# A change to a kernel

A Trainium2 kernel in Tile for eight cores. Each change is traced through the code before it is run; then its result is given, and at the end why.

## The inputs

From the reference program:

~~~python
kernel_name = 'mk_seq_preln_d1_jaxref_r8_7dae99'
_drawn_inputs = setup_float32
def setup_float32(seed: int=0):
    np.random.seed(seed)
    _w = jnp.asarray
    def _L0_attn_setup():
        import jax, jax.numpy as jnp
        import numpy as np
        import math
        DIM_EMB = 128
        DIM_QK = 128
        DIM_V = 128
        NORM_FACT = 1.0 / math.sqrt(DIM_EMB)
        key = jax.random.key(0)
        k0, k1, k2, k3 = jax.random.split(key, 4)
        x = jax.random.normal(k0, (4, 512, DIM_EMB), dtype=jnp.float32)
        s = 1.0 / math.sqrt(DIM_EMB)
        Wq = jax.random.uniform(k1, (DIM_QK, DIM_EMB), jnp.float32, -s, s)
        Wk = jax.random.uniform(k2, (DIM_QK, DIM_EMB), jnp.float32, -s, s)
        Wv = jax.random.uniform(k3, (DIM_V, DIM_EMB), jnp.float32, -s, s)
        return {'x': x, 'Wq': Wq, 'Wk': Wk, 'Wv': Wv}
    _L0_attn_in = _L0_attn_setup()
    def _L0_ffn_setup():
        import jax, jax.numpy as jnp
        import numpy as np
        B, S, D, E = (4, 256, 128, 8)
        H = 2 * D
        key = jax.random.key(0)
        ks = jax.random.split(key, 7)
        s_d = 1.0 / np.sqrt(D)
        s_h = 1.0 / np.sqrt(H)
        return {'x': jax.random.normal(ks[0], (B, S, D), dtype=jnp.float32), 'w_router': jax.random.normal(ks[1], (D, E), dtype=jnp.float32) * s_d, 'b_router': jnp.zeros((E,), dtype=jnp.float32), 'w1': jax.random.normal(ks[2], (E, D, H), dtype=jnp.float32) * s_d, 'b1': jnp.zeros((E, H), dtype=jnp.float32), 'w2': jax.random.normal(ks[3], (E, H, D), dtype=jnp.float32) * s_h, 'b2': jnp.zeros((E, D), dtype=jnp.float32)}
    _L0_ffn_in = _L0_ffn_setup()
    _d = {'L0_attn_x': _L0_attn_in['x'], 'L0_attn_Wq': _L0_attn_in['Wq'], 'L0_attn_Wk': _L0_attn_in['Wk'], 'L0_attn_Wv': _L0_attn_in['Wv'], 'L0_ffn_w_router': _L0_ffn_in['w_router'], 'L0_ffn_b_router': _L0_ffn_in['b_router'], 'L0_ffn_w1': _L0_ffn_in['w1'], 'L0_ffn_b1': _L0_ffn_in['b1'], 'L0_ffn_w2': _L0_ffn_in['w2'], 'L0_ffn_b2': _L0_ffn_in['b2']}
    _x0 = _d['L0_attn_x']
    _d['L0_attn_x'] = jax.random.normal(jax.random.fold_in(jax.random.key(0), 1), (4, 1024, 128), dtype=_x0.dtype)
    del _x0
    return _d
def setup_float32(seed=0):
    import zlib
    import numpy as np
    out = dict(_drawn_inputs(seed))
    spreads = {'L0_ffn_b_router': (0.0, 0.1), 'L0_ffn_b1': (0.0, 0.305), 'L0_ffn_b2': (0.0, 0.1)}
    factors = {}
    for name, (base, spread) in spreads.items():
        noise = np.random.default_rng([zlib.crc32(name.encode()), seed]).standard_normal(out[name].shape)
        drawn = base * np.exp(spread * noise) if base else spread * noise
        out[name] = jnp.asarray(drawn.astype(out[name].dtype))
    for name, factor in factors.items():
        out[name] = (out[name] * factor).astype(out[name].dtype)
    return out
def setup_inputs():
    return {k: jnp.asarray(v).astype(jnp.bfloat16) for k, v in setup_float32(0).items()}
~~~

## The kernel

This version passes the check below.

~~~python
import math
import concourse.bass as bass
from concourse import mybir
from concourse.kernels.custom_comms.operand import get_peer_info
from concourse.libnrt import PhysicalAddress, logical_to_physical_core_id
BF = mybir.dt.bfloat16
F32 = mybir.dt.float32
ACTF = mybir.ActivationFunctionType
ALU = mybir.AluOpType
AX = mybir.AxisListType
EPS = 1e-5
BIG = 1e30
I32 = mybir.dt.int32
PM = (5, 0)
NP = max(PM)
LO = min(PM)
GATED = {(0, 5), (1, 3), (1, 4), (1, 5)}
G0, G1 = 3, 6
ENG = (mybir.EngineType.PE, mybir.EngineType.Activation, mybir.EngineType.DVE)
ORDERED = {*ENG, mybir.EngineType.Pool}
NORM2 = 43.0
ON_POOL = {(0, 7), (1, 6), (1, 7)}
SPLIT = set()
R128 = math.sqrt(128.0)
def input_shard_spec():
    return {"L0_attn_x": (("core_a", "core_b"), None, None)}
def kernel(tc, ins, outs):
    nc = tc.nc
    out = outs[0]
    x = ins["L0_attn_x"]
    with (
        tc.sbuf_pool(name="const", bufs=1) as cp,
        tc.sbuf_pool(name="work", bufs=1) as wp,
        tc.psum_pool(name="ps", bufs=1) as pp,
    ):
        def acc(name, dt=F32):
            return pp.tile([128, 512 if dt == F32 else 1024], dt, name=name, tag="acc", bufs=8)
        x_sb = wp.tile([128, 8, 128], BF, name="x_sb")
        xv = x[0].rearrange("(h g p j) d -> h p g (j d)", h=2, g=2, p=128, j=2)
        for h in range(2):
            nc.sync.dma_start(
                out=x_sb[:, 4 * h : 4 * h + 4, :].rearrange("p (g j) d -> p g (j d)", g=2), in_=xv[h])
        nc.scalar.preload_act_table_set("natural_log_exp_and_others")
        wq = cp.tile([128, 128], BF, name="wq")
        wk = cp.tile([128, 128], BF, name="wk")
        wv = cp.tile([128, 128], BF, name="wv")
        nc.scalar.dma_start(out=wq[:], in_=ins["L0_attn_Wq"][:, :])
        nc.scalar.dma_start(out=wk[:], in_=ins["L0_attn_Wk"][:, :])
        nc.scalar.dma_start(out=wv[:], in_=ins["L0_attn_Wv"][:, :])
        b1n = cp.tile([8, 256], BF, name="b1n")
        nc.sync.dma_start(out=b1n[:], in_=ins["L0_ffn_b1"][:, :])
        w1 = cp.tile([128, 8, 256], BF, name="w1")
        w2 = cp.tile([128, 8, 2, 128], BF, name="w2")
        wr = cp.tile([128, 8], BF, name="wr")
        nc.sync.dma_start(out=w2[:], in_=ins["L0_ffn_w2"].rearrange("e (p c) d -> p e c d", c=2))
        nc.sync.dma_start(out=w1[:], in_=ins["L0_ffn_w1"].rearrange("e d h -> d e h"))
        nc.sync.dma_start(out=wr[:], in_=ins["L0_ffn_w_router"][:, :])
        zz = cp.tile([128, 512], BF, name="zz")
        nc.vector.memset(zz[:], 0.0)
        ones = cp.tile([128, 128], BF, name="ones")
        nc.vector.memset(ones[:], 1.0)
        epsc = cp.tile([128, 1], F32, name="epsc")
        nc.gpsimd.memset(epsc[:], EPS)
        ident = cp.tile([128, 128], BF, name="ident")
        nc.gpsimd.memset(ident[:], 0.0)
        nc.gpsimd.affine_select(
            out=ident[:], in_=ident[:], compare_op=ALU.not_equal, fill=1.0, base=0,
            pattern=[[-1, 128]], channel_multiplier=1,
        )
        def warm(n, name):
            d_ps = acc(name)
            for _ in range(n):
                nc.tensor.matmul(d_ps[:, 0:512], lhsT=zz[:, 0:128], rhs=zz[:], start=True, stop=True)
        every = [wp.tile([128, 7, 256], BF, name=f"every{g}") for g in range(2)]
        nc.gpsimd.memset(every[0][:], 0.0)
        nc.gpsimd.memset(every[1][:, 0:6, :], 0.0)
        b2p = cp.tile([128, 128], BF, name="b2p")
        nc.vector.memset(b2p[:].bitcast(F32), 0.0)
        nc.sync.dma_start(out=b2p[0:8, :], in_=ins["L0_ffn_b2"][:, :])
        brp = cp.tile([128, 8], BF, name="brp")
        nc.vector.memset(brp[:], 0.0)
        nc.sync.dma_start(out=brp[0:1, :], in_=ins["L0_ffn_b_router"][:].unsqueeze(0))
        xown = wp.tile([128, 4, 128], BF, name="xown")
        rev = cp.tile([128, 2, 8], F32, name="rev")
        pv = cp.tile([128, 1], F32, name="pv")
        eye = cp.tile([8, 8], F32, name="eye")
        neg = cp.tile([8, 8], F32, name="neg")
        pen = cp.tile([128, NP, 2, 128], BF, name="pen")
        b1t = cp.tile([128, 2, 8], F32, name="b1t")
        nb1 = cp.tile([128, 2, 8], F32, name="nb1")
        tab = [cp.tile([128, 128], BF, name=f"tab{q}") for q in range(2)]
        tf = [cp.tile([40, 128], F32, name=f"tf{q}") for q in range(2)]
        sel = cp.tile([128, 40], BF, name="sel")
        noth = cp.tile([128, 8, 8], BF, name="noth")
        rb1 = cp.tile([128, 8, 2], BF, name="rb1")
        radj = cp.tile([128, 8 - LO, 2, 40], BF, name="radj")
        for z in (sel, radj, pen, *tab):
            zf = z[:].bitcast(F32)
            nc.vector.memset(zf, 0.0)
        def constants():
            nc.gpsimd.iota(rev[:], pattern=[[0, 2], [-1, 8]], base=8, channel_multiplier=0,
                           allow_small_or_imprecise_dtypes=True)
            nc.gpsimd.memset(pv[:], -1.0)
            for r0 in (0, 32):
                nc.gpsimd.iota(pv[r0 : r0 + 8, :], pattern=[[0, 1]], base=8, channel_multiplier=-1,
                               allow_small_or_imprecise_dtypes=True)
            for r0 in (0, 32):
                nc.gpsimd.tensor_copy(sel[0:8, r0 : r0 + 8], ident[0:8, 0:8])
            nc.gpsimd.memset(noth[:], -1.0)
            nc.gpsimd.affine_select(out=noth[:], in_=noth[:], compare_op=ALU.not_equal, fill=0.0, base=0,
                                    pattern=[[1, 8], [-1, 8]], channel_multiplier=0)
            nc.gpsimd.memset(noth[:, G0:G1, :], 0.0)
            nc.gpsimd.affine_select(out=noth[:, G0:G1, :], in_=noth[:, G0:G1, :], compare_op=ALU.not_equal, fill=1.0,
                                    base=G0, pattern=[[1, G1 - G0], [-1, 8]], channel_multiplier=0)
        def bias_columns():
            b1_ps = acc("b1_ps", BF)
            for c in range(2):
                nc.tensor.transpose(
                    b1_ps[:, c * 8 : c * 8 + 8],
                    b1n[:].rearrange("e (p c) -> e c p", c=2)[:, c, :],
                    ident[0:8, 0:8],
                )
            return b1_ps
        def bias_rest(b1_ps):
            nc.vector.tensor_copy(b1t[:], b1_ps[:, 0:16].rearrange("p (c e) -> p c e", c=2))
            nc.gpsimd.tensor_scalar(out=rb1[:].rearrange("p e c -> p c e"), in0=b1t[:], scalar1=0.0, scalar2=None,
                                    op0=ALU.max)
            nc.gpsimd.tensor_copy(rb1[:, G0:G1, :].rearrange("p e c -> p c e"), b1t[:, :, G0:G1])
            nc.gpsimd.tensor_scalar(out=nb1[:], in0=b1t[:], scalar1=-1.0, scalar2=None, op0=ALU.mult)
            for r0 in (0, 32):
                nc.gpsimd.tensor_tensor(
                    out=radj[:, :, :, r0 : r0 + 8],
                    in0=rb1[:, LO:8, :].unsqueeze(3).to_broadcast([128, 8 - LO, 2, 8]),
                    in1=noth[:, LO:8, :].unsqueeze(2).to_broadcast([128, 8 - LO, 2, 8]), op=ALU.mult)
            nc.gpsimd.tensor_copy(eye[:], ident[0:8, 0:8])
            nc.gpsimd.tensor_scalar(out=neg[:], in0=eye[:], scalar1=-1.0, scalar2=BIG, op0=ALU.add, op1=ALU.mult)
            penalties(range(0, NP))
        def penalties(es):
            for e in es:
                nc.gpsimd.tensor_scalar(
                    out=pen[0:8, e, :, :], in0=b1n[:].rearrange("e (p c) -> e c p", c=2),
                    scalar1=eye[:, e : e + 1], scalar2=neg[:, e : e + 1], op0=ALU.mult, op1=ALU.add)
        tps = {}
        def bias_table(q, es):
            first = q not in tps
            if first:
                tps[q] = acc(f"t_ps{q}")
            if q == 0 and first:
                nc.tensor.matmul(tps[q][0:40, 0:128], lhsT=sel[:], rhs=b2p[:], start=True, stop=False)
            last = 7 if q == 0 else PM[0] - 1
            for e in es:
                for c in range(2):
                    nc.tensor.matmul(tps[q][0:40, 0:128], lhsT=radj[:, e - LO, c, :], rhs=w2[:, e, c, :],
                                     start=(q == 1 and first and e == es[0] and c == 0),
                                     stop=(e == last and c == 1))
            return tps[q]
        def copy_table(q, t_ps):
            nc.scalar.copy(tf[q][:], t_ps[0:40, 0:128])
        def split_table(q):
            if q == 1:
                nc.gpsimd.tensor_tensor(out=tf[1][:], in0=tf[1][:], in1=tf[0][:], op=ALU.add)
            nc.gpsimd.tensor_copy(tab[q][0:40, :], tf[q][:])
            nc.gpsimd.tensor_tensor(out=tab[q][32:40, :], in0=tf[q][32:40, :], in1=tab[q][32:40, :], op=ALU.subtract)
        st = wp.tile([128, 8, 3], F32, name="st")
        rs = wp.tile([128, 8], F32, name="rs")
        rl = wp.tile([128, 8], F32, name="rl")
        nm = wp.tile([128, 8], F32, name="nm")
        xh = wp.tile([128, 8, 128], BF, name="xh")
        xt = wp.tile([128, 1024], BF, name="xt")
        a_sb = cp.tile([128, 128], BF, name="a_sb")
        wvt = cp.tile([128, 128], BF, name="wvt")
        gt = wp.tile([128, 512], BF, name="gt")
        def xhat(j, eng):
            if eng is nc.scalar:
                nc.scalar.activation(xh[:, j, :], x_sb[:, j, :], ACTF.Identity,
                                     bias=nm[:, j : j + 1], scale=rs[:, j : j + 1])
            else:
                eng.tensor_scalar(
                    out=xh[:, j, :], in0=x_sb[:, j, :], scalar1=st[:, j, 1:2],
                    scalar2=rs[:, j : j + 1], op0=ALU.subtract, op1=ALU.mult)
        def neg_mean(h):
            hs = slice(4 * h, 4 * h + 4)
            nc.vector.scalar_tensor_tensor(out=nm[:, hs], in0=st[:, hs, 1], scalar=-1.0, in1=rs[:, hs],
                                           op0=ALU.mult, op1=ALU.mult)
        def front():
            half_pe = nc.tensor.partition_id() % 2
            half_g = nc.gpsimd.partition_id() % 2
            warm(6, "warm0")
            for h in range(2):
                hs = slice(4 * h, 4 * h + 4)
                for g in range(2 * h, 2 * h + 2):
                    nc.vector.bn_stats(
                        out=st[:, 2 * g : 2 * g + 2, :].rearrange("p t s -> p (t s)"),
                        in_=x_sb[:, 2 * g : 2 * g + 2, :].rearrange("p t d -> p d t"),
                    )
                nc.scalar.activation(rl[:, hs], st[:, hs, 2], ACTF.Ln, bias=epsc[:], scale=1.0 / 128.0)
                nc.scalar.activation(rs[:, hs], rl[:, hs], ACTF.Exp, scale=-0.5)
            neg_mean(0)
            for j in range(3):
                xhat(j, nc.vector)
            neg_mean(1)
            for j, eng in ((7, nc.gpsimd), (3, nc.scalar), (4, nc.vector), (5, nc.vector), (6, nc.scalar)):
                xhat(j, eng)
            nc.gpsimd.tensor_copy(xown[:], x_sb[:, bass.ds(half_g * 4, 4), :])
            nc.gpsimd.memset(every[1][:, 6, :], 0.0)
            constants()
            a_ps = acc("a_ps")
            nc.tensor.matmul(a_ps[:, 0:128], lhsT=wq[:], rhs=wk[:], start=True, stop=True)
            nc.scalar.copy(a_sb[:], a_ps[:, 0:128])
            xt_ps = [acc(f"xt_ps{h}", BF) for h in range(2)]
            for j in range(8):
                nc.tensor.transpose(xt_ps[j // 4][:, (j % 4) * 128 : (j % 4 + 1) * 128], xh[:, j, :], ident[:])
            wvt_ps = acc("wvt_ps", BF)
            nc.tensor.transpose(wvt_ps[:, 0:128], wv[:], ident[:])
            nc.vector.tensor_copy(xt[:, 0:512], xt_ps[0][:, 0:512])
            nc.vector.tensor_copy(xt[:, 512:1024], xt_ps[1][:, 0:512])
            b1_ps = bias_columns()
            warm(2, "warm1")
            for q, cpy in ((0, nc.scalar.copy), (1, nc.vector.tensor_copy)):
                g_ps = acc(f"g_ps{q}")
                nc.tensor.matmul(g_ps[:, 0:256], lhsT=a_sb[:], rhs=xt[:, bass.ds(half_pe * 512 + q * 256, 256)],
                                 start=True, stop=True)
                cpy(gt[:, 256 * q : 256 * q + 256], g_ps[:, 0:256])
            nc.vector.tensor_scalar(out=wvt[:], in0=wvt_ps[:, 0:128], scalar1=1.0 / R128, scalar2=None, op0=ALU.mult)
            warm(1, "warm2")
            bias_rest(b1_ps)
        va = wp.tile([128, 8, 129], BF, name="va")
        nc.gpsimd.memset(va[:, :, 128:129], 1.0)
        def values(h):
            v_ps = acc(f"v_ps{h}")
            for j in range(4):
                k = 4 * h + j
                nc.tensor.matmul(v_ps[:, j * 128 : (j + 1) * 128], lhsT=xt[:, k * 128 : (k + 1) * 128],
                                 rhs=wvt[:], start=True, stop=True)
            nc.vector.tensor_copy(va[:, 4 * h : 4 * h + 4, 0:128],
                                  v_ps[:].rearrange("p (a b) -> p a b", a=4))
        h1 = wp.tile([128, 4, 128], F32, name="h1")
        rc = wp.tile([128, 4], F32, name="rc")
        st2 = wp.tile([128, 4, 3], F32, name="st2")
        rs2 = wp.tile([128, 4], F32, name="rs2")
        rl2 = wp.tile([128, 4], F32, name="rl2")
        x2 = wp.tile([128, 4, 128], BF, name="x2")
        x2t = wp.tile([128, 512], BF, name="x2t")
        pt = wp.tile([128, 2, 8, 256], BF, name="pt")
        lmx = wp.tile([128, 4], F32, name="lmx")
        dl = wp.tile([128, 4, 8], F32, name="dl")
        sl = wp.tile([128, 4, 8], F32, name="sl")
        ixc = wp.tile([128, 4], BF, name="ixc")
        ex = wp.tile([128, 4, 8], F32, name="ex")
        pr = wp.tile([128, 4], F32, name="pr")
        prs = wp.tile([128, 4], F32, name="prs")
        oht = wp.tile([128, 512], BF, name="oht")
        ixp = {}
        x2m = wp.tile([128, 2, 8, 256], BF, name="x2m")
        hm = wp.tile([128, 2, 8, 2, 256], BF, name="hm")
        fin = [wp.tile([128, 256], BF, name=f"fin{g}") for g in range(2)]
        dg = wp.tile([128, 4, 128], BF, name="dg")
        mx = wp.tile([128, 4, 2], F32, name="mx")
        def true_max():
            for t in range(4):
                for kk in range(2):
                    l_ps = acc(f"l_ps{t}{kk}")
                    nc.tensor.matmul(l_ps[:], lhsT=gt[:, t * 128 : (t + 1) * 128],
                                     rhs=xt[:, kk * 512 : kk * 512 + 512], start=True, stop=True)
                    nc.vector.tensor_reduce(out=mx[:, t, kk : kk + 1], in_=l_ps[:], axis=AX.X, op=ALU.max)
                nc.vector.tensor_tensor(out=mx[:, t, 0:1], in0=mx[:, t, 0:1], in1=mx[:, t, 1:2], op=ALU.max)
                nc.vector.tensor_scalar(out=dg[:, t, :], in0=ident[:], scalar1=mx[:, t, 0:1], scalar2=-1.0,
                                        op0=ALU.mult, op1=ALU.mult)
        def logits(q, kk):
            lt_ps = acc(f"lt_ps{q}{kk}")
            for k2 in range(2):
                k = kk * 2 + k2
                nc.tensor.matmul(lt_ps[:, k2 * 256 : (k2 + 1) * 256], lhsT=xt[:, k * 128 : (k + 1) * 128],
                                 rhs=gt[:, q * 256 : (q + 1) * 256], start=True, stop=True)
            nc.scalar.activation(pt[:, q, 2 * kk : 2 * kk + 2, :].rearrange("p a b -> p (a b)"), lt_ps[:], ACTF.Exp)
        def shifted_logits(k):
            lt_ps = acc(f"ls_ps{k}")
            nc.tensor.matmul(lt_ps[:], lhsT=ones[:], rhs=dg[:].rearrange("p a b -> p (a b)"), start=True, stop=False)
            nc.tensor.matmul(lt_ps[:], lhsT=xt[:, k * 128 : (k + 1) * 128], rhs=gt[:], start=False, stop=True)
            nc.scalar.activation(pt[:, :, k, :], lt_ps[:].rearrange("p (q n) -> p q n", q=2), ACTF.Exp)
        ops = {}
        def slot(d, key, name, again):
            if not again:
                d[key] = acc(name)
            return d[key]
        def mix(t, again, ks=range(8)):
            q, i = t // 2, t % 2
            if ks[0] == 0:
                slot(ops, t, f"o_ps{t}", again and t > 1)
            for k in ks:
                nc.tensor.matmul(ops[t][:, 0:129], lhsT=pt[:, q, k, i * 128 : (i + 1) * 128], rhs=va[:, k, :],
                                 start=(k == 0), stop=(k == 7))
        def inverse(t):
            nc.vector.reciprocal(rc[:, t : t + 1], ops[t][:, 128:129])
        def residual(t):
            nc.vector.scalar_tensor_tensor(
                out=h1[:, t, :], in0=ops[t][:, 0:128], scalar=rc[:, t : t + 1], in1=xown[:, t, :],
                op0=ALU.mult, op1=ALU.add)
        hs = wp.tile([128, 4, 128], F32, name="hs")
        def residual_split(t):
            nc.scalar.activation(hs[:, t, :], ops[t][:, 0:128], ACTF.Copy, scale=rc[:, t : t + 1])
            nc.gpsimd.tensor_tensor(out=h1[:, t, :], in0=hs[:, t, :], in1=xown[:, t, :], op=ALU.add)
        def stats2(q):
            qs = slice(2 * q, 2 * q + 2)
            nc.vector.bn_stats(
                out=st2[:, qs, :].rearrange("p t s -> p (t s)"),
                in_=h1[:, qs, :].rearrange("p t d -> p d t"),
            )
        def xhat2(q):
            x2t_ps = acc(f"x2t_ps{q}", BF)
            for t in range(2 * q, 2 * q + 2):
                nc.vector.tensor_scalar(
                    out=x2[:, t, :], in0=h1[:, t, :], scalar1=st2[:, t, 1:2],
                    scalar2=rs2[:, t : t + 1], op0=ALU.subtract, op1=ALU.mult)
                nc.tensor.transpose(x2t_ps[:, (t - 2 * q) * 128 : (t - 2 * q + 1) * 128], x2[:, t, :], ident[:])
            return x2t_ps
        def evac2(q, x2t_ps):
            nc.vector.tensor_copy(x2t[:, 256 * q : 256 * q + 256], x2t_ps[:, 0:256])
        rps = {}
        def scores(q):
            r_ps = slot(rps, q, f"r_ps{q}", False)
            for t in range(2):
                rr = r_ps[:, t * 8 : t * 8 + 8]
                nc.tensor.matmul(rr, lhsT=x2t[:, q * 256 + t * 128 : q * 256 + (t + 1) * 128], rhs=wr[:],
                                 start=True, stop=False)
                nc.tensor.matmul(rr, lhsT=ones[:], rhs=brp[:], start=False, stop=True)
        def router(q):
            qs = slice(2 * q, 2 * q + 2)
            r_ps = rps[q]
            lg = r_ps[:, 0:16].rearrange("p (a b) -> p a b", a=2)
            nc.vector.tensor_reduce(out=lmx[:, qs], in_=lg, axis=AX.X, op=ALU.max)
            for t in range(2):
                nc.vector.scalar_tensor_tensor(out=sl[:, 2 * q + t, :], in0=lg[:, t, :],
                                               scalar=lmx[:, 2 * q + t : 2 * q + t + 1], in1=rev[:, 0, :],
                                               op0=ALU.is_ge, op1=ALU.mult)
            nc.vector.tensor_reduce(out=ixc[:, qs], in_=sl[:, qs, :], axis=AX.X, op=ALU.max)
            nc.vector.tensor_tensor(out=dl[:, qs, :], in0=lg, in1=lmx[:, qs].unsqueeze(2).to_broadcast([128, 2, 8]),
                                    op=ALU.subtract)
        ixs = wp.tile([128, 2, 256], BF, name="ixs")
        def copy_index(q):
            (nc.vector.tensor_copy if q else nc.scalar.copy)(ixs[:, q, :], ixp[q][:, 0:256])
        def index(q, again=False):
            ixp[q] = acc(f"ix_ps{q}", BF)
            for t in range(2):
                nc.tensor.transpose(ixp[q][:, t * 128 : (t + 1) * 128],
                                    ixc[:, 2 * q + t : 2 * q + t + 1].to_broadcast([128, 128]), ident[:])
        def onehot(q):
            nc.vector.tensor_scalar(out=oht[:, q * 256 : q * 256 + 256], in0=ixs[:, q, :] if q else ixp[q][:, 0:256], scalar1=pv[:],
                                    scalar2=None, op0=ALU.is_equal)
        def exps(q):
            qs = slice(2 * q, 2 * q + 2)
            nc.scalar.activation(ex[:, qs, :], dl[:, qs, :], ACTF.Exp)
        def prob(q):
            qs = slice(2 * q, 2 * q + 2)
            nc.vector.tensor_reduce(out=prs[:, qs], in_=ex[:, qs, :], axis=AX.X, op=ALU.add)
            nc.vector.reciprocal(pr[:, qs], prs[:, qs])
        w1v = w1[:].rearrange("p e (h c) -> p e c h", c=2)
        def gate(q, e):
            nc.vector.tensor_scalar(out=x2m[:, q, e, :], in0=ixs[:, q, :] if q else ixp[q][:, 0:256],
                                    scalar1=float(8 - e), scalar2=None, op0=ALU.is_equal)
        def masked(q, e):
            if (q, e) in ON_POOL:
                m = x2m[:, q, e, :]
                nc.gpsimd.tensor_scalar(out=m, in0=ixs[:, q, :], scalar1=float(8 - e), scalar2=None, op0=ALU.is_equal)
                nc.gpsimd.tensor_tensor(out=m, in0=m, in1=x2t[:, 256 * q : 256 * q + 256], op=ALU.mult)
                return
            nc.vector.scalar_tensor_tensor(
                out=x2m[:, q, e, :], in0=ixs[:, q, :], scalar=float(8 - e),
                in1=x2t[:, 256 * q : 256 * q + 256], op0=ALU.is_equal, op1=ALU.mult)
        def layer1(q, e):
            for c in range(2):
                if c == 0 or (q, e) in SPLIT:
                    hps[q, e, c] = acc(f"h_ps{q}{e}{c}")
                else:
                    hps[q, e, c] = hps[q, e, 0]
                rhs = x2t[:, 256 * q : 256 * q + 256] if (q, e) in GATED else x2m[:, q, e, :]
                nc.tensor.matmul(hps[q, e, c][:, c * 256 : c * 256 + 256], lhsT=w1v[:, e, c, :], rhs=rhs,
                                 start=True, stop=True)
        def relu1(q, e, cs=range(2)):
            for c in cs:
                hc = hps[q, e, c][:, c * 256 : c * 256 + 256]
                if (q, e) in GATED:
                    nc.vector.scalar_tensor_tensor(out=hm[:, q, e, c, :], in0=hc, scalar=nb1[:, c, e : e + 1],
                                                   in1=x2m[:, q, e, :], op0=ALU.max, op1=ALU.mult)
                elif c == 1 and (q, e) in SPLIT:
                    nc.vector.tensor_scalar(out=hm[:, q, e, c, :], in0=hc, scalar1=b1t[:, c, e : e + 1], scalar2=0.0,
                                            op0=ALU.add, op1=ALU.max)
                else:
                    nc.scalar.activation(hm[:, q, e, c, :], hc, ACTF.Relu, bias=b1t[:, c, e : e + 1])
        hps = {}
        def open1(q, e, again=False):
            hp = slot(hps, (q, e), f"h_ps{q}{e}", again)
            for c in range(2):
                nc.tensor.matmul(hp[:, c * 256 : c * 256 + 256], lhsT=w1v[:, e, c, :],
                                 rhs=x2t[:, 256 * q : 256 * q + 256], start=(c == 0), stop=False)
        def close1(q, e):
            hp = hps[q, e]
            for c in range(2):
                nc.tensor.matmul(hp[:, c * 256 : c * 256 + 256], lhsT=pen[:, e, c, :],
                                 rhs=oht[:, 256 * q : 256 * q + 256], start=False, stop=(c == 1))
            ho = hm[:, q, e, :, :].rearrange("p c n -> p (c n)")
            nc.scalar.activation(ho, hp[:], ACTF.Relu)
        yp = {}
        def layer2(q, e, last=False, ts=None):
            for t in range(2) if ts is None else ts:
                first = (q, t) not in yp
                if first:
                    yp[q, t] = acc(f"y_ps{q}{t}") if q or not t else yp[q, 0]
                yt = yp[q, t][:, t * 128 : t * 128 + 128]
                own = q == 1
                for c in range(2):
                    nc.tensor.matmul(yt, lhsT=hm[:, q, e, c, t * 128 : (t + 1) * 128], rhs=w2[:, e, c, :],
                                     start=(first and c == 0 and (own or t == 0)),
                                     stop=(last and c == 1 and (own or t == 1)))
        def lookup(q):
            for t in range(2):
                nc.tensor.matmul(yp[q, t][:, t * 128 : t * 128 + 128],
                                 lhsT=oht[:, q * 256 + t * 128 : q * 256 + (t + 1) * 128], rhs=tab[q][:],
                                 start=False, stop=False)
        def finish(q):
            for t in range(2):
                nc.vector.scalar_tensor_tensor(
                    out=fin[q][:, t * 128 : t * 128 + 128], in0=yp[q, t][:, t * 128 : t * 128 + 128],
                    scalar=pr[:, 2 * q + t : 2 * q + t + 1], in1=h1[:, 2 * q + t, :], op0=ALU.mult, op1=ALU.add)
        sq = wp.tile([128, 512], BF, name="sq")
        inr = wp.tile([128, 4], BF, name="inr")
        flag = wp.tile([128, 1], I32, name="flag")
        def squares():
            nc.vector.tensor_tensor(out=sq[:], in0=gt[:], in1=gt[:], op=ALU.mult)
        def norms():
            n_ps = acc("n_ps")
            for t in range(4):
                nc.tensor.matmul(n_ps[:, t : t + 1], lhsT=sq[:, t * 128 : (t + 1) * 128], rhs=ones[:, 0:1],
                                 start=True, stop=True)
            nc.vector.tensor_scalar(out=inr[:], in0=n_ps[:, 0:4], scalar1=NORM2, scalar2=None, op0=ALU.is_le)
        def verdict():
            c_ps = acc("c_ps")
            nc.tensor.matmul(c_ps[:, 0:4], lhsT=ones[:], rhs=inr[:], start=True, stop=True)
            with nc.allow_low_precision("integers up to 512"):
                nc.vector.tensor_reduce(out=flag[:], in_=c_ps[:, 0:4], axis=AX.X, op=ALU.add)
        def stats2_act(q):
            qs = slice(2 * q, 2 * q + 2)
            nc.scalar.activation(rl2[:, qs], st2[:, qs, 2], ACTF.Ln, bias=epsc[:], scale=1.0 / 128.0)
            nc.scalar.activation(rs2[:, qs], rl2[:, qs], ACTF.Exp, scale=-0.5)
        def attend(again):
            if again:
                true_max()
                for k in range(8):
                    shifted_logits(k)
            else:
                front()
                squares()
                logits(0, 0)
                logits(0, 1)
                values(0)
                logits(0, 2)
                norms()
                values(1)
                logits(0, 3)
                logits(1, 0)
                logits(1, 1)
                verdict()
                mix(0, again, range(4))
                mix(1, again, range(4))
            for t in range(2):
                mix(t, again, range(0 if again else 4, 8))
            for t in range(2):
                inverse(t)
            for t in range(2):
                residual(t)
            if not again:
                logits(1, 2)
                logits(1, 3)
                t_ps = bias_table(0, range(PM[0], 8))
            stats2(0)
            for k in range(0, 8, 2):
                mix(2, again, range(k, k + 2))
                mix(3, again, range(k, k + 2))
            if not again:
                nc.vector.tensor_copy(tf[0][:], t_ps[0:40, 0:128])
            good = None if again else nc.values_load(flag[0:1, 0:1], engines=ENG, min_val=0, max_val=512)
            stats2_act(0)
            return good
        def experts():
            bias_table(1, range(0, 2))
            xa = xhat2(0)
            inverse(2)
            inverse(3)
            residual_split(2)
            residual_split(3)
            split_table(0)
            bias_table(1, range(2, 4))
            evac2(0, xa)
            scores(0)
            for e in range(4):
                open1(0, e)
            router(0)
            index(0)
            open1(0, 4)
            tp = bias_table(1, range(4, 5))
            layer1(0, 5)
            stats2(1)
            onehot(0)
            gate(0, 5)
            stats2_act(1)
            copy_index(0)
            copy_table(1, tp)
            masked(0, 7)
            split_table(1)
            exps(0)
            close1(0, 0)
            close1(0, 1)
            xa = xhat2(1)
            close1(0, 2)
            relu1(0, 5, (0,))
            evac2(1, xa)
            masked(0, 6)
            relu1(0, 5, (1,))
            close1(0, 3)
            scores(1)
            layer2(0, 0)
            close1(0, 4)
            layer1(0, 6)
            router(1)
            prob(0)
            layer2(0, 1)
            layer1(1, 3)
            index(1)
            copy_index(1)
            relu1(0, 6)
            layer1(0, 7)
            relu1(0, 7)
            masked(1, 0)
            masked(1, 6)
            masked(1, 7)
            exps(1)
            gate(1, 3)
            masked(1, 1)
            relu1(1, 3)
            layer2(0, 5)
            layer2(0, 2)
            layer1(1, 0)
            relu1(1, 0)
            lookup(0)
            layer2(0, 3)
            layer1(1, 4)
            layer2(0, 4)
            layer1(1, 1)
            relu1(1, 1)
            gate(1, 4)
            masked(1, 2)
            relu1(1, 4)
            layer2(0, 6)
            layer1(1, 5)
            gate(1, 5)
            layer2(0, 7, True)
            finish(0)
            relu1(1, 5)
            layer1(1, 2)
            relu1(1, 2)
            layer2(1, 3)
            layer1(1, 6)
            relu1(1, 6)
            onehot(1)
            layer2(1, 0)
            layer1(1, 7)
            layer2(1, 4)
            prob(1)
            relu1(1, 7)
            layer2(1, 1)
            lookup(1)
            layer2(1, 5)
            layer2(1, 2)
            for t in range(2):
                for e in (6, 7):
                    layer2(1, e, e == 7, (t,))
            finish(1)
        with tc.manual_schedule(engines=ORDERED):
            good = attend(False)
            with tc.If(good < 512):
                attend(True)
            experts()
        ov = out.rearrange("b s d -> (b s d)").rearrange("(r g p f) -> g p r f", r=8, g=2, p=128)
        with tc.collective(replica_groups=[list(range(8))], shared_outs=[e[:] for e in every], sems=2) as cc:
            for arm in tc.SwitchCoreId([mybir.EngineType.Pool], n=128):
                rank = arm.logical % 8
                base = arm.logical - rank
                pas = [PhysicalAddress.from_phys(logical_to_physical_core_id(base + r, arm.node_id_4),
                                                 node_id=arm.node_id_4) for r in range(8)]
                for g in range(2):
                    if rank:
                        peer = get_peer_info(pas[rank], pas[0])
                        cc.remote_dma(every[g][:, rank - 1, :], fin[g][:], remote_sem=cc.sems[g],
                                      pid=peer.peer_pid, routing_id=peer.peer_routing_id, dma_engine_mask=peer.peer_dma_mask)
                    else:
                        if g == 0:
                            cc.wait_entry_barrier(synchronizes=[e[:] for e in every])
                        inc = sum(bin(get_peer_info(pas[r], pas[0]).peer_dma_mask).count("1")
                                  for r in range(1, 8))
                        cc.wait_inc(cc.sems[g], inc, acquire=[every[g][:]])
        with tc.manual_schedule(engines={mybir.EngineType.SP}):
            nc.sync.dma_start(out=ov[0][:, 0, :], in_=fin[0][:])
            nc.sync.dma_start(out=ov[0][:, 1:8, :], in_=every[0][:])
            nc.sync.dma_start(out=ov[1][:, 0, :], in_=fin[1][:])
            nc.sync.dma_start(out=ov[1][:, 1:8, :], in_=every[1][:])
~~~

## The check

Each version is built for the chip and then run in the instruction-level simulator with its race detector on. The run must end, and the outputs must be finite and agree with the reference within bounds. A version can fail by a data race, a semaphore race, a deadlock, NaN or inf, wrong values, a read of memory that it has not written, or a refusal by the build. The simulator fills memory that was never written with NaN and refuses most reads of bytes that still belong to an earlier tile. Tile gives a tile its slot at its first write; tiles of one tag take their slots in the order in which the code first writes them, while other ready work may be reordered; a deadlock over slots is found when the kernel is built.

## Change 1, to the kernel above

~~~diff
--- before.py
+++ after.py
@@ -49,6 +49,9 @@
         nc.scalar.dma_start(out=wv[:], in_=ins["L0_attn_Wv"][:, :])
         b1n = cp.tile([8, 256], BF, name="b1n")
         nc.sync.dma_start(out=b1n[:], in_=ins["L0_ffn_b1"][:, :])
+        b2p = cp.tile([128, 128], BF, name="b2p")
+        nc.vector.memset(b2p[:].bitcast(F32), 0.0)
+        nc.sync.dma_start(out=b2p[0:8, :], in_=ins["L0_ffn_b2"][:, :])
         w1 = cp.tile([128, 8, 256], BF, name="w1")
         w2 = cp.tile([128, 8, 2, 128], BF, name="w2")
         wr = cp.tile([128, 8], BF, name="wr")
@@ -72,11 +75,6 @@
             for _ in range(n):
                 nc.tensor.matmul(d_ps[:, 0:512], lhsT=zz[:, 0:128], rhs=zz[:], start=True, stop=True)
         every = [wp.tile([128, 7, 256], BF, name=f"every{g}") for g in range(2)]
-        nc.gpsimd.memset(every[0][:], 0.0)
-        nc.gpsimd.memset(every[1][:, 0:6, :], 0.0)
-        b2p = cp.tile([128, 128], BF, name="b2p")
-        nc.vector.memset(b2p[:].bitcast(F32), 0.0)
-        nc.sync.dma_start(out=b2p[0:8, :], in_=ins["L0_ffn_b2"][:, :])
         brp = cp.tile([128, 8], BF, name="brp")
         nc.vector.memset(brp[:], 0.0)
         nc.sync.dma_start(out=brp[0:1, :], in_=ins["L0_ffn_b_router"][:].unsqueeze(0))
@@ -89,7 +87,7 @@
         b1t = cp.tile([128, 2, 8], F32, name="b1t")
         nb1 = cp.tile([128, 2, 8], F32, name="nb1")
         tab = [cp.tile([128, 128], BF, name=f"tab{q}") for q in range(2)]
-        tf = [cp.tile([40, 128], F32, name=f"tf{q}") for q in range(2)]
+        tf = cp.tile([40, 2, 128], F32, name="tf")
         sel = cp.tile([128, 40], BF, name="sel")
         noth = cp.tile([128, 8, 8], BF, name="noth")
         rb1 = cp.tile([128, 8, 2], BF, name="rb1")
@@ -104,14 +102,23 @@
             for r0 in (0, 32):
                 nc.gpsimd.iota(pv[r0 : r0 + 8, :], pattern=[[0, 1]], base=8, channel_multiplier=-1,
                                allow_small_or_imprecise_dtypes=True)
-            for r0 in (0, 32):
-                nc.gpsimd.tensor_copy(sel[0:8, r0 : r0 + 8], ident[0:8, 0:8])
+            nc.gpsimd.tensor_copy(eye[:], ident[0:8, 0:8])
+            nc.gpsimd.tensor_scalar(out=neg[:], in0=eye[:], scalar1=-1.0, scalar2=BIG, op0=ALU.add, op1=ALU.mult)
+            nc.gpsimd.tensor_scalar(out=nb1[:], in0=b1t[:], scalar1=-1.0, scalar2=None, op0=ALU.mult)
+            penalties(range(0, NP))
+            split_table(0)
+            split_table(1)
+        def patterns():
+            nc.gpsimd.memset(every[0][:].bitcast(F32), 0.0)
             nc.gpsimd.memset(noth[:], -1.0)
             nc.gpsimd.affine_select(out=noth[:], in_=noth[:], compare_op=ALU.not_equal, fill=0.0, base=0,
                                     pattern=[[1, 8], [-1, 8]], channel_multiplier=0)
             nc.gpsimd.memset(noth[:, G0:G1, :], 0.0)
             nc.gpsimd.affine_select(out=noth[:, G0:G1, :], in_=noth[:, G0:G1, :], compare_op=ALU.not_equal, fill=1.0,
                                     base=G0, pattern=[[1, G1 - G0], [-1, 8]], channel_multiplier=0)
+            for r0 in (0, 32):
+                nc.gpsimd.tensor_copy(sel[0:8, r0 : r0 + 8], ident[0:8, 0:8])
+            nc.gpsimd.memset(every[1][:, 0:6, :].bitcast(F32), 0.0)
         def bias_columns():
             b1_ps = acc("b1_ps", BF)
             for c in range(2):
@@ -122,45 +129,39 @@
                 )
             return b1_ps
         def bias_rest(b1_ps):
-            nc.vector.tensor_copy(b1t[:], b1_ps[:, 0:16].rearrange("p (c e) -> p c e", c=2))
+            nc.scalar.copy(b1t[:], b1_ps[:, 0:16].rearrange("p (c e) -> p c e", c=2))
             nc.gpsimd.tensor_scalar(out=rb1[:].rearrange("p e c -> p c e"), in0=b1t[:], scalar1=0.0, scalar2=None,
                                     op0=ALU.max)
             nc.gpsimd.tensor_copy(rb1[:, G0:G1, :].rearrange("p e c -> p c e"), b1t[:, :, G0:G1])
-            nc.gpsimd.tensor_scalar(out=nb1[:], in0=b1t[:], scalar1=-1.0, scalar2=None, op0=ALU.mult)
             for r0 in (0, 32):
                 nc.gpsimd.tensor_tensor(
                     out=radj[:, :, :, r0 : r0 + 8],
                     in0=rb1[:, LO:8, :].unsqueeze(3).to_broadcast([128, 8 - LO, 2, 8]),
                     in1=noth[:, LO:8, :].unsqueeze(2).to_broadcast([128, 8 - LO, 2, 8]), op=ALU.mult)
-            nc.gpsimd.tensor_copy(eye[:], ident[0:8, 0:8])
-            nc.gpsimd.tensor_scalar(out=neg[:], in0=eye[:], scalar1=-1.0, scalar2=BIG, op0=ALU.add, op1=ALU.mult)
-            penalties(range(0, NP))
         def penalties(es):
             for e in es:
                 nc.gpsimd.tensor_scalar(
                     out=pen[0:8, e, :, :], in0=b1n[:].rearrange("e (p c) -> e c p", c=2),
                     scalar1=eye[:, e : e + 1], scalar2=neg[:, e : e + 1], op0=ALU.mult, op1=ALU.add)
-        tps = {}
-        def bias_table(q, es):
-            first = q not in tps
-            if first:
-                tps[q] = acc(f"t_ps{q}")
-            if q == 0 and first:
-                nc.tensor.matmul(tps[q][0:40, 0:128], lhsT=sel[:], rhs=b2p[:], start=True, stop=False)
-            last = 7 if q == 0 else PM[0] - 1
+        t_ps = []
+        def bias_table(q):
+            if not t_ps:
+                t_ps.append(acc("t_ps"))
+            ts = t_ps[0][0:40, q * 128 : q * 128 + 128]
+            if q == 0:
+                nc.tensor.matmul(ts, lhsT=sel[:], rhs=b2p[:], start=True, stop=False)
+            es = range(PM[0]) if q else range(PM[0], 8)
             for e in es:
                 for c in range(2):
-                    nc.tensor.matmul(tps[q][0:40, 0:128], lhsT=radj[:, e - LO, c, :], rhs=w2[:, e, c, :],
-                                     start=(q == 1 and first and e == es[0] and c == 0),
-                                     stop=(e == last and c == 1))
-            return tps[q]
-        def copy_table(q, t_ps):
-            nc.scalar.copy(tf[q][:], t_ps[0:40, 0:128])
+                    nc.tensor.matmul(ts, lhsT=radj[:, e - LO, c, :], rhs=w2[:, e, c, :],
+                                     start=(q == 1 and e == es[0] and c == 0), stop=(e == es[-1] and c == 1))
+        def copy_tables():
+            nc.vector.tensor_copy(tf[:], t_ps[0][0:40, 0:256].rearrange("p (q d) -> p q d", q=2))
         def split_table(q):
             if q == 1:
-                nc.gpsimd.tensor_tensor(out=tf[1][:], in0=tf[1][:], in1=tf[0][:], op=ALU.add)
-            nc.gpsimd.tensor_copy(tab[q][0:40, :], tf[q][:])
-            nc.gpsimd.tensor_tensor(out=tab[q][32:40, :], in0=tf[q][32:40, :], in1=tab[q][32:40, :], op=ALU.subtract)
+                nc.gpsimd.tensor_tensor(out=tf[:, 1, :], in0=tf[:, 1, :], in1=tf[:, 0, :], op=ALU.add)
+            nc.gpsimd.tensor_copy(tab[q][0:40, :], tf[:, q, :])
+            nc.gpsimd.tensor_tensor(out=tab[q][32:40, :], in0=tf[32:40, q, :], in1=tab[q][32:40, :], op=ALU.subtract)
         st = wp.tile([128, 8, 3], F32, name="st")
         rs = wp.tile([128, 8], F32, name="rs")
         rl = wp.tile([128, 8], F32, name="rl")
@@ -185,7 +186,10 @@
         def front():
             half_pe = nc.tensor.partition_id() % 2
             half_g = nc.gpsimd.partition_id() % 2
-            warm(6, "warm0")
+            patterns()
+            warm(3, "warm0")
+            bias_rest(bias_columns())
+            warm(3, "warm3")
             for h in range(2):
                 hs = slice(4 * h, 4 * h + 4)
                 for g in range(2 * h, 2 * h + 2):
@@ -202,7 +206,7 @@
             for j, eng in ((7, nc.gpsimd), (3, nc.scalar), (4, nc.vector), (5, nc.vector), (6, nc.scalar)):
                 xhat(j, eng)
             nc.gpsimd.tensor_copy(xown[:], x_sb[:, bass.ds(half_g * 4, 4), :])
-            nc.gpsimd.memset(every[1][:, 6, :], 0.0)
+            nc.gpsimd.memset(every[1][:, 6, :].bitcast(F32), 0.0)
             constants()
             a_ps = acc("a_ps")
             nc.tensor.matmul(a_ps[:, 0:128], lhsT=wq[:], rhs=wk[:], start=True, stop=True)
@@ -214,16 +218,14 @@
             nc.tensor.transpose(wvt_ps[:, 0:128], wv[:], ident[:])
             nc.vector.tensor_copy(xt[:, 0:512], xt_ps[0][:, 0:512])
             nc.vector.tensor_copy(xt[:, 512:1024], xt_ps[1][:, 0:512])
-            b1_ps = bias_columns()
-            warm(2, "warm1")
+            bias_table(0)
             for q, cpy in ((0, nc.scalar.copy), (1, nc.vector.tensor_copy)):
                 g_ps = acc(f"g_ps{q}")
                 nc.tensor.matmul(g_ps[:, 0:256], lhsT=a_sb[:], rhs=xt[:, bass.ds(half_pe * 512 + q * 256, 256)],
                                  start=True, stop=True)
                 cpy(gt[:, 256 * q : 256 * q + 256], g_ps[:, 0:256])
             nc.vector.tensor_scalar(out=wvt[:], in0=wvt_ps[:, 0:128], scalar1=1.0 / R128, scalar2=None, op0=ALU.mult)
-            warm(1, "warm2")
-            bias_rest(b1_ps)
+            bias_table(1)
         va = wp.tile([128, 8, 129], BF, name="va")
         nc.gpsimd.memset(va[:, :, 128:129], 1.0)
         def values(h):
@@ -450,6 +452,7 @@
             else:
                 front()
                 squares()
+                copy_tables()
                 logits(0, 0)
                 logits(0, 1)
                 values(0)
@@ -471,25 +474,19 @@
             if not again:
                 logits(1, 2)
                 logits(1, 3)
-                t_ps = bias_table(0, range(PM[0], 8))
             stats2(0)
             for k in range(0, 8, 2):
                 mix(2, again, range(k, k + 2))
                 mix(3, again, range(k, k + 2))
-            if not again:
-                nc.vector.tensor_copy(tf[0][:], t_ps[0:40, 0:128])
             good = None if again else nc.values_load(flag[0:1, 0:1], engines=ENG, min_val=0, max_val=512)
             stats2_act(0)
             return good
         def experts():
-            bias_table(1, range(0, 2))
             xa = xhat2(0)
             inverse(2)
             inverse(3)
             residual_split(2)
             residual_split(3)
-            split_table(0)
-            bias_table(1, range(2, 4))
             evac2(0, xa)
             scores(0)
             for e in range(4):
@@ -497,16 +494,13 @@
             router(0)
             index(0)
             open1(0, 4)
-            tp = bias_table(1, range(4, 5))
             layer1(0, 5)
             stats2(1)
             onehot(0)
             gate(0, 5)
             stats2_act(1)
             copy_index(0)
-            copy_table(1, tp)
             masked(0, 7)
-            split_table(1)
             exps(0)
             close1(0, 0)
             close1(0, 1)
@@ -539,10 +533,10 @@
             relu1(1, 3)
             layer2(0, 5)
             layer2(0, 2)
+            lookup(0)
+            layer2(0, 3)
             layer1(1, 0)
             relu1(1, 0)
-            lookup(0)
-            layer2(0, 3)
             layer1(1, 4)
             layer2(0, 4)
             layer1(1, 1)
@@ -568,9 +562,9 @@
             prob(1)
             relu1(1, 7)
             layer2(1, 1)
-            lookup(1)
             layer2(1, 5)
             layer2(1, 2)
+            lookup(1)
             for t in range(2):
                 for e in (6, 7):
                     layer2(1, e, e == 7, (t,))
~~~

### Trace

1. The diff, hunk by hunk.
 - b2p: tile, memset and DMA move ahead of w1. The early zeroing of `every` is removed at its old place.
 - tf: two [40,128] F32 tiles become one `tf` of [40,2,128].
 - `constants()`: the `sel` copies and the `noth` work leave. `eye`, `neg`, `nb1`, `penalties`, `split_table(0)` and `split_table(1)` come in. A new `patterns()` holds `every`, `noth` and `sel`.
 - `bias_rest`: b1t is now written by ScalarE, and the nb1, eye, neg and pen work leaves.
 - `bias_table`: one accumulator `t_ps`, columns 0:128 for q=0 and 128:256 for q=1. `copy_tables()` is one VectorE copy of both.
 - `front()`: `patterns()`, split warms, `bias_rest(bias_columns())` early, `bias_table(0)` and `bias_table(1)` in place of warm1 and warm2.
 - `attend`: `copy_tables()` after `squares()`, old table calls removed.
 - `experts`: old table and split calls removed, `lookup(0)`, `layer2(0, 3)` and `lookup(1)` moved.

2. b2p. `nc.vector.memset(b2p[:].bitcast(F32), 0.0)` covers [128,64] F32, which is all 128 bf16 columns. The DMA then writes rows 0:8, a write after a write that Tile orders. The first reader is the matmul with `rhs=b2p[:]` in `bias_table(0)`, later in the code. Closed by those two writes.

3. `every`. Viewed as F32, `every[0]` is [128,7,128] and `every[1][:, 0:6, :]` is [128,6,128]; slice 6 is zeroed by its own line in `front()`. All seven slices are still written before the collective. Closed.

4. `patterns()` is called first in `front()`. It reads `ident`, written by the GpSimd memset and affine_select earlier, and writes `sel[0:8, ...]` after the VectorE zeroing loop `for z in (sel, radj, pen, *tab)`. `noth` is complete before `bias_rest` reads it. Closed by code order, from which Tile draws the dependences.

5. `bias_rest(bias_columns())`. b1_ps is written by two transposes of b1n, columns 0:16. `nc.scalar.copy(b1t[:], ...)` reads bf16 from PSUM on ScalarE and writes F32 to SBUF; the Trainium skill's PSUM page lets ScalarE read any dtype. The GpSimd instructions that follow read only b1t, rb1 and noth, all in SBUF. Closed.

6. `constants()`, new part. The call stays in `front()`, just after the memset of `every[1][:, 6, :]`.
 - eye reads ident; neg reads eye.
 - nb1 reads b1t, written by the earlier `bias_rest`.
 - `penalties(range(0, NP))` runs e=0 to 4, reading b1n, eye and neg.
 These four have writers. Then come `split_table(0)` and `split_table(1)`. The Python names are defined by the time `front()` runs, so no name error arises.

7. Question: who writes `tf` before `split_table(0)` reads it? Its first instruction is `nc.gpsimd.tensor_copy(tab[q][0:40, :], tf[:, q, :])`, reading tf[0:40, 0, 0:128]. The writers of `tf` are:
 - `nc.vector.tensor_copy(tf[:], t_ps[0][0:40, 0:256]...)` in `copy_tables()`;
 - the in-place add in `split_table(1)`, which writes only tf[:,1,:] and itself reads tf.
 There is no memset of tf: the loop that zeroes tiles lists `sel, radj, pen, *tab` only. `copy_tables()` is called in `attend(False)` after `front()` and `squares()`.

8. The sequence in the code is therefore: `attend(False)` calls `front()`; `front()` calls `constants()`; `constants()` issues split_table(0) and split_table(1); `front()` goes on to a_ps, the transposes, `bias_table(0)`, g_ps and `bias_table(1)`; `front()` returns; `squares()`; `copy_tables()`. At the read, even the PSUM tile `t_ps` has no instruction yet, since `t_ps.append(acc("t_ps"))` happens in `bias_table(0)`.

9. Could Tile place the read behind the later write? Tile draws RAW, WAR and WAW from the history of accesses as the instructions are traced. The read is traced first, so the pair read-then-`copy_tables` is a WAR: the VectorE write waits for the GpSimd reads, never the reverse. In addition the block runs under `tc.manual_schedule(engines=ORDERED)` with Pool and DVE in the set. No schedule delivers the table data to `split_table`.

10. Trips of split_table. q=0: the copy reads 40 rows of unwritten tf, then `tab[0][32:40, :]` is formed from tf[32:40, 0, :] minus tab. q=1: the add reads tf[:,1,:] and tf[:,0,:], both unwritten, writes tf[:,1,:], and tab[1] is derived from that. Later `copy_tables()` fills tf, but nothing reads it again: the old `split_table` calls in `experts()` are removed. If the run continued, tab would carry the NaN fill into `lookup(0)` and `lookup(1)`. The read itself comes first.

11. PSUM table groups. q=0 starts with `start=True` on the sel matmul over columns 0:128 and ends with stop at e=7, c=1. It has 1 + 3·2 = 7 matmuls. q=1 has 5·2 = 10 matmuls in columns 128:256, with start at e=0, c=0. That start clears the bank's bits on the quadrants of the 40 rows, but not data, as the skill's PSUM page says. The q=0 group is already finished. Closed by the call order of `bias_table(0)` before `bias_table(1)`.

12. Slots of tag acc, 8 of them: warm0, b1_ps, warm3, a_ps, xt_ps0, xt_ps1, wvt_ps, t_ps. Then g_ps0 takes a freed slot, for instance warm0's, and g_ps1 b1_ps's. lt_ps00, lt_ps01, v_ps0, lt_ps02, n_ps and v_ps1 follow. v_ps1 may need the slot of t_ps, released by `copy_tables()`, which stands on VectorE right after `squares()`. squares needs gt, whose g_ps come earlier. No cycle through the slots appears.

13. Does `copy_tables()` waiting for the GpSimd reads make a cycle? Those reads wait only on earlier GpSimd work, on b1t from ScalarE and on x_sb, none of it behind `copy_tables()`. `bias_table` needs radj from `bias_rest`, earlier on GpSimd than `constants()`. No cycle.

14. Moved lookups. `lookup(0)` now precedes `layer1(1, 0)`; yp[0,0] and yp[0,1] were opened by `layer2(0, 0)`. `lookup(1)` follows `layer2(1, 2)` and precedes the closing e=7 pass. Both use start=False and stop=False inside open groups. Closed.

15. Weighing. One fault, certain on every schedule: `split_table(0)` in `constants()` reads all of tf[:,0,:] before any instruction has written `tf`, since `copy_tables()` comes later in code. It is met in the first part of the kernel, ahead of any NaN that could reach an output. The forecast is a failure by a read of memory never written; a builder complaint about the tile without a slot, or NaN reported instead, are the lesser alternatives.

Verdict before the run: it reads memory that it has not written, or goes out of bounds (chance of passing: 2 in 100).

### Result

The version read memory that it had not written, or went out of bounds.

~~~text
concourse.bass_interp.WorkerFailure: Worker process crashed during simulation: 1 (exit code 1), 2 (exit code 1), 3 (exit code 1), 4 (exit code 1), 5 (exit code 1), 6 (exit code 1), 7 (exit code 1), 8 (exit code 1)
Worker 1 raised RuntimeError: Attempt to read data for sbuf tensor tf_150 (id: 32) accessed memory that's uninitialized
(The other workers' errors are in this exception's `raised`, and on stderr.)
~~~

## Trying a fix

Steps 7 to 9 found it: the uninitialized `tf_150` on workers 1 to 8 is `tf`, read by `split_table(0)` inside `constants()` before `copy_tables()` writes it. Both splits must follow that copy; directly behind it they still precede the `If` and the lookups.

~~~diff
--- before.py
+++ after.py
@@ -107,6 +107,4 @@
             nc.gpsimd.tensor_scalar(out=nb1[:], in0=b1t[:], scalar1=-1.0, scalar2=None, op0=ALU.mult)
             penalties(range(0, NP))
-            split_table(0)
-            split_table(1)
         def patterns():
             nc.gpsimd.memset(every[0][:].bitcast(F32), 0.0)
@@ -454,4 +452,6 @@
                 squares()
                 copy_tables()
+                split_table(0)
+                split_table(1)
                 logits(0, 0)
                 logits(0, 1)
~~~

The copy fills all 40 rows and both halves of `tf`, so each split reads written data, and `tab` is ready before `lookup(0)`. GpSimd now waits for `bias_table(1)` through VectorE; those matmuls need `radj`, which GpSimd made earlier, so no cycle arises. Accumulators are one fewer than before the change. What remains is a fault in the early bias chain or moved lookups that the crash hid; none appears in the order of the code. Chance of passing: 88 in 100.

The patched version passed the check.

The pass confirms that issuing both splits behind `copy_tables()` cures the fault; the patched version was not run on a chip. It gives up only their early place in `constants()`. A spot in `experts()` before `lookup(0)` would also do by the code. "on workers 1 to 8" is too wide: the tensor is printed for worker 1. "one fewer" is false: `warm1`, `warm2`, `t_ps0`, `t_ps1` went, `warm3`, `t_ps` came: two fewer.

## Why change 1 failed

The check supplies the rule: memory must be written before it is read. The order comes from the code. Before the change, `split_table(0)` stood in `experts()`, behind the VectorE copy into `tf[0]` in `attend`, and `split_table(1)` stood behind `copy_table(1, tp)`.

A chip would be harmed too: by the code, `tab` would be built from leftover SBUF contents, and `lookup` would add the wrong rows (not run on a chip).

The trace in hindsight. The forecast before the first run was right. Steps 7 and 8 decided it: they list every writer of `tf` and place `copy_tables()` after `front()`. Step 9 shows that no reordering could rescue the read.

Two steps are incomplete. Step 12 says "lt_ps00, lt_ps01, v_ps0, lt_ps02, n_ps and v_ps1 follow", but the code goes on with lt_ps03, lt_ps10 and more, so "No cycle through the slots appears" was argued from a part of the list. The message comes from the simulation, so this version had been built, and a deadlock over slots is found when the kernel is built; the patched version also makes the same `acc` calls in the same order.

Step 13 says that the GpSimd reads wait "only on earlier GpSimd work, on b1t from ScalarE and on x_sb", which is too short a list: `xhat(7, nc.gpsimd)`, earlier on GpSimd, also waits for `st` from VectorE and `rs` from ScalarE, and `tab` and `pen` were zeroed on VectorE. None of these stands behind `copy_tables()`, so its conclusion holds.

The patched version passes with the moved lookups kept.

To carry over. When a helper's calls are moved into an earlier function of a Tile kernel, list each buffer it reads and find, in call order, the instruction that fills it; Tile orders a read traced first ahead of the later write.
